# Two-layer cross-attention with image-prompt tokens and cosine weighting

A Trainium2 kernel in Tile, and a series of changes to it. Each change is traced through the code, then its result is given.

The kernel runs 16 turns (4 batches of 4 query tiles), each in 5 groups of 4 heads, and every group passes 8 stops. Layer-0 score tiles come from `ep`, 8 slots of `e0`. Layer-1 score tiles come from `e1p`, 6 slots of `e1`, and in the last group and the closing loop from `ep`. The TensorEngine work is kept in program order, while the deques `late`, `proj`, `l1`, `ew` and `wait_pv` spread projections, layer-1 steps, exponentials and value products over the stops. Scores reach SBUF from two `sc` tiles of PSUM, and their maxima are broadcast through DRAM before the Scalar engine takes the exponentials. Tracked dependencies and slot releases order the engines.

## The inputs

The reference program's inputs, by name, type and shape:

~~~text
x: float32 [4, 512, 320]
ctx_2048: float32 [4, 1024, 512]
fside_S_0: float32 [512]
L0_xattn_W_q: float32 [320, 320]
L0_xattn_W_k: float32 [512, 320]
L0_xattn_W_v: float32 [512, 320]
L0_xattn_W_k_ip: float32 [512, 320]
L0_xattn_W_v_ip: float32 [512, 320]
L0_xattn_W_out: float32 [320, 320]
L0_xattn_b_out: float32 [320]
L1_xattn_Wq: float32 [320, 320]
L1_xattn_Wk: float32 [320, 512]
L1_xattn_Wv: float32 [320, 512]
L1_xattn_Wk_ip: float32 [320, 512]
L1_xattn_Wv_ip: float32 [320, 512]
L1_xattn_Wo: float32 [320, 320]
L1_xattn_bo: float32 [320]
~~~

## The kernel

This version passes the check below.

~~~python
from collections import deque
from contextlib import ExitStack
import numpy as np
import concourse.bacc as bacc
import concourse.bass as bass
import concourse.tile as tile
from concourse import mybir
from concourse._compat import with_exitstack
from concourse.bass_utils import run_bass_kernel_spmd
from concourse.masks import make_identity
F32 = mybir.dt.float32
AF = mybir.ActivationFunctionType
ALU = mybir.AluOpType
AX = mybir.AxisListType
PSUM = bass.MemoryType.PSUM
DRAM = bass.MemoryType.DRAM
P = 128
B, S, C = 4, 512, 320
T, E = 1024, 512
H, D = 20, 16
NIP = 4
NTXT0 = T - NIP
NTXT1 = 77
ST = S // P
TT = T // P
EC = E // P
CK = ((0, 128), (128, 128), (256, 64))
NC = len(CK)
HG = H // 4
TURNS = [(b, s) for b in range(B) for s in range(ST)]
NP = H // 2
NQ = ST * HG
QT = 256
V0W = D + NIP + 1
V1W = D + 1
V1P = H * V1W + 15
V1Q = 4 * V1W + 15
EH = E // 2
WIN = EH + V0W
TH = TT // 2
NEVER = -1e30
ZW = 32
ATTN_SCALE = 0.25
SEM_SCALE = 0.5
EPS2 = 1e-24
@with_exitstack
def xattn_pair(ctx_stack: ExitStack, tc: tile.TileContext, a: dict, out: bass.AP):
    nc = tc.nc
    def pool(name, bufs, **kw):
        return ctx_stack.enter_context(tc.tile_pool(name=name, bufs=bufs, **kw))
    cst = pool("cst", 1)
    big = pool("big", 1)
    wts = pool("wts", 2)
    ep = pool("ep", 8)
    e1p = pool("e1p", 6)
    st2 = pool("st2", 2)
    st3 = pool("st3", 3)
    dr = pool("dr", 3, space=DRAM)
    ps_sc = pool("ps_sc", 2, space=PSUM)
    ps_qs = pool("ps_qs", 1, space=PSUM)
    ps_tp = pool("ps_tp", 1, space=PSUM)
    def mm(out, lhsT, rhs, start, stop, on=False):
        tc.keep_in_program_order(nc.tensor.matmul(out, lhsT=lhsT, rhs=rhs, start=start, stop=stop, skip_group_check=on))
    def tr(out, in_, ident):
        tc.keep_in_program_order(nc.tensor.transpose(out, in_, ident))
    ending = [False]
    idle = [True]
    turn_of = [0]
    def tp(name):
        turn_of[0] += 1
        if idle[0] and turn_of[0] % 4:
            return ps_qs.tile([P, 512], F32, tag=f"qs{turn_of[0] % 4 - 1}", name=name)
        return ps_tp.tile([P, 512], F32, tag="tp", name=name)
    copies = [0]
    def evac(o, i):
        copies[0] += 1
        if copies[0] % 2:
            nc.vector.tensor_copy(o, i)
        else:
            nc.scalar.copy(o, i)
    ident = cst.tile([P, P], F32, name="ident")
    make_identity(nc, ident)
    kq = [cst.tile([P, T], F32, name=f"kq{l}") for l in range(2)]
    qq = [cst.tile([P, P], F32, name=f"qq{l}") for l in range(2)]
    zz = [cst.tile([P, ZW], F32, name=f"zz{l}") for l in range(2)]
    xv = {n: cst.tile([P, TH, V0W + EH + V0W], F32, name=f"xv_{n}") for n in ("11", "21", "t3", "t4")}
    xs = {n: cst.tile([P, TH, EH], F32, name=f"xs_{n}") for n in ("22", "t1", "t2")}
    own = cst.tile([H * NIP, H, D], F32, name="own")
    mask = cst.tile([P, TT + 1], F32, name="mask")
    last = cst.tile([P, 2], F32, name="last")
    drop = cst.tile([P, 1], F32, name="drop")
    wq = [cst.tile([P, NC, C], F32, name=f"wq{i}") for i in range(2)]
    wo0 = cst.tile([P, NC, C], F32, name="wo0")
    wo1 = cst.tile([P, NC, C], F32, name="wo1")
    bo = [cst.tile([P, C], F32, name=f"bo{i}") for i in range(2)]
    spat = cst.tile([P, ST], F32, name="spat")
    def load_chunks(t, name):
        for c, (c0, n) in enumerate(CK):
            nc.sync.dma_start(t[:n, c, :], a[name][c0 : c0 + n, :])
    def load_x(b, s, ns, pl, tag):
        t = pl.tile([P, ns, C], F32, tag=tag, name=f"{tag}_{b}_{s}")
        nc.sync.dma_start(t, a["x"][b, s * P : (s + ns) * P, :].rearrange("(t p) c -> p t c", p=P))
        return t
    recent = []
    def load_w(b, *names):
        for k, t in recent:
            if k == (b, names):
                return t
        t = wts.tile([P, EC, C + NIP], F32, tag="w", name=f"{'_'.join(names)}_{b}_{len(recent)}_{turn_of[0]}")
        for i, name in enumerate(names):
            src = a[name].rearrange("(n p) c -> p n c", p=P)
            if len(names) == 1:
                nc.sync.dma_start(t[:, :, 0:C], src)
            else:
                nc.sync.dma_start(t[:, :, i * 64 : i * 64 + 64], src[:, :, 2 * P : C])
        if names == ("L0_xattn_W_v",):
            nc.gpsimd.tensor_copy(t[:, :, C:], ipnT[:, :, b * NIP : (b + 1) * NIP])
        recent.append(((b, names), t))
        del recent[:-2]
        return t
    for w in (*wq, wo0, wo1):
        nc.vector.memset(w[64:, NC - 1, :], 0.0)
    load_chunks(wq[0], "L0_xattn_W_q")
    nc.scalar.dma_start(bo[0], a["L0_xattn_b_out"].partition_broadcast(P))
    for l in range(2):
        nc.vector.memset(zz[l], 0.0)
    nc.gpsimd.memset(last, 1.0)
    nc.gpsimd.memset(last[:, 1:2], -1.0)
    nc.gpsimd.affine_select(out=last, in_=last, compare_op=ALU.is_ge, fill=0.0, base=P - NIP - 1,
                            pattern=[[0, 2]], channel_multiplier=-1)
    nc.gpsimd.memset(drop, 0.0)
    nc.gpsimd.affine_select(out=drop, in_=drop, compare_op=ALU.is_ge, fill=NEVER, base=P - NIP - 1,
                            pattern=[[0, 1]], channel_multiplier=-1)
    for n in ("21", "t4"):
        nc.gpsimd.memset(xv[n], 0.0)
    nc.gpsimd.memset(xs["22"], 0.0)
    nc.gpsimd.memset(mask, 1.0)
    nc.gpsimd.affine_select(out=mask[:, 0:1], in_=mask[:, 0:1], compare_op=ALU.is_ge, fill=0.0, base=NTXT1 - 1,
                            pattern=[[0, 1]], channel_multiplier=-1)
    nc.gpsimd.affine_select(out=mask[:, 1:2], in_=mask[:, 1:2], compare_op=ALU.is_ge, fill=0.0, base=-NTXT1,
                            pattern=[[0, 1]], channel_multiplier=1)
    nc.gpsimd.memset(own, 1.0)
    nc.gpsimd.affine_select(out=own, in_=own, compare_op=ALU.is_ge, fill=0.0, base=0,
                            pattern=[[-NIP, H], [0, D]], channel_multiplier=1)
    nc.gpsimd.affine_select(out=own, in_=own, compare_op=ALU.is_ge, fill=0.0, base=NIP - 1,
                            pattern=[[NIP, H], [0, D]], channel_multiplier=-1)
    ipnT = cst.tile([P, EC, B * NIP], F32, name="ipnT")
    def normalised_ip():
        ipraw = st2.tile([B * NIP, E], F32, tag="pc", name="ipraw")
        for b in range(B):
            nc.scalar.dma_start(ipraw[b * NIP : (b + 1) * NIP, :], a["ctx_2048"][b, NTXT0:T, :])
        ipsq = st2.tile([B * NIP, E], F32, tag="pc", name="ipsq")
        ipn = cst.tile([B * NIP, 1], F32, name="ipn")
        nc.scalar.activation(ipsq, ipraw, AF.Square, accum_out=ipn)
        nc.vector.tensor_scalar(ipn, ipn, EPS2, None, ALU.max)
        ipl = cst.tile([B * NIP, 1], F32, name="ipl")
        nc.scalar.activation(ipl, ipn, AF.Sqrt)
        ipr = cst.tile([B * NIP, 1], F32, name="ipr")
        nc.vector.reciprocal(ipr, ipl)
        nc.vector.tensor_scalar(ipsq, ipraw, ipr, None, ALU.mult)
        pt = tp("pt_ipn")
        for e in range(EC):
            tr(pt[:, e * 16 : (e + 1) * 16], ipsq[:, e * P : (e + 1) * P], ident[:16, :16])
        nc.vector.tensor_copy(ipnT.rearrange("p e n -> p (e n)"), pt[:, 0 : EC * 16])
    class Batch:
        pass
    def zero_below(t):
        nc.gpsimd.memset(t[64:, NC - 1, :], 0.0)
        return t
    def transposed_x(src, ns, name, tag):
        n = ns * P
        t = zero_below(big.tile([P, NC, n], F32, tag=tag, name=name))
        def part(chunks):
            pt = tp(f"pt_{name}_{chunks[0]}")
            for k, c in enumerate(chunks):
                c0, m = CK[c]
                for j in range(ns):
                    tr(pt[:m, k * n + j * P : k * n + (j + 1) * P], src[:, j, c0 : c0 + m], ident)
            k = len([c for c in chunks if c < NC - 1])
            if k:
                evac(t[:, 0:k, :], pt[:, 0 : k * n].rearrange("p (c s) -> p c s", c=k))
            if NC - 1 in chunks:
                evac(t[:64, NC - 1, :], pt[:64, k * n : (k + 1) * n])
        return t, [lambda c=c: part(c) for c in (((0, 1), (2,)) if ns == 2 else ((0, 1, 2),))]
    def queries(t, ns, w, dst, name, tag):
        n = ns * P
        o = st2.tile([P, NC, n], F32, tag=tag, name=f"qs_{name}")
        def part(chunks):
            pt = tp(f"pt_{name}_{chunks[0]}")
            for k, c in enumerate(chunks):
                c0, m = CK[c]
                for i in range(NC):
                    mm(pt[:m, k * n : (k + 1) * n], w[:, i, c0 : c0 + m], t[:, i, :], i == 0, i == NC - 1)
            k = len([c for c in chunks if c < NC - 1])
            if k:
                nc.vector.tensor_scalar(o[:, 0:k, :], pt[:, 0 : k * n].rearrange("p (c s) -> p c s", c=k), ATTN_SCALE, None,
                                        ALU.mult)
            if NC - 1 in chunks:
                nc.vector.tensor_scalar(o[:64, NC - 1, :], pt[:64, k * n : (k + 1) * n], ATTN_SCALE, None, ALU.mult)
                nc.sync.dma_start(dst[0 : 2 * P, :].rearrange("(c p) s -> p c s", p=P), o[:, 0:2, :])
                nc.sync.dma_start(dst[2 * P : C, :], o[:64, NC - 1, :])
        return [lambda c=c: part(c) for c in (((0, 1), (2,)) if ns == 2 else ((0, 1, 2),))]
    def projections(b):
        z = Batch()
        z.kd = [dr.tile([C, T], F32, tag=f"k{l}", name=f"kd{l}_{b}") for l in range(2)]
        z.v0d = dr.tile([P, TT, H * V0W], F32, tag="v0", name=f"v0d_{b}")
        z.v1d = dr.tile([P, TT + 1, V1P], F32, tag="v1", name=f"v1d_{b}")
        z.q0d = dr.tile([C, S], F32, tag="q0", name=f"q0d_{b}")
        z.q1d = {}
        z.td = [dr.tile([P, TH, EH], F32, tag=f"t{i}", name=f"td{i}_{b}") for i in range(4)]
        z.xr = {}
        steps = []
        def quarter(n):
            tiles = (n, n + TH)
            box = {}
            def buffer(tag, shape):
                pl = big if b else ep if tag == "raw" else e1p
                return pl.tile(shape, F32, tag=tag if b else {"raw": "e0", "cT": "e1"}[tag], name=f"{tag}_{b}_{n}")
            def load():
                box["raw"] = buffer("raw", [P, 2, E])
                for i, t in enumerate(tiles):
                    nc.sync.dma_start(box["raw"][:, i, :], a["ctx_2048"][b, t * P : (t + 1) * P, :])
                box["cT"] = buffer("cT", [P, EC, QT])
            def turn(half):
                if half == 0:
                    load()
                pt = tp(f"pt_cT_{b}_{n}_{half}")
                for e in range(2):
                    ee = 2 * half + e
                    for i in range(2):
                        tr(pt[:, e * QT + i * P : e * QT + (i + 1) * P], box["raw"][:, i, ee * P : (ee + 1) * P], ident)
                evac(box["cT"][:, 2 * half : 2 * half + 2, :].rearrange("p e t -> p (e t)"), pt)
            def sums():
                x = [[box["raw"][:, i, k * EH : (k + 1) * EH] for k in range(2)] for i in range(2)]
                t = [st2.tile([P, 2, EH], F32, tag="vst", name=f"sums{k}_{b}_{n}") for k in range(2)]
                (t1, t2), (t3, t4) = [(u[:, 0, :], u[:, 1, :]) for u in t]
                one, minus = (last[:, 0:1], last[:, 1:2]) if n == TH - 1 else (1.0, -1.0)
                nc.vector.tensor_tensor(t1, x[0][1], x[0][0], ALU.subtract)
                nc.vector.scalar_tensor_tensor(t2, x[1][1], one, t1, ALU.mult, ALU.subtract)
                nc.vector.scalar_tensor_tensor(t3, x[1][1], minus, x[0][1], ALU.mult, ALU.add)
                nc.vector.scalar_tensor_tensor(t4, x[1][0], one, t2, ALU.mult, ALU.subtract)
                for i in range(4):
                    nc.sync.dma_start(z.td[i][:, n, :], t[i // 2][:, i % 2, :])
            def key_parts(l):
                if l == 0:
                    m = QT if n < TH - 1 else QT - NIP
                    return (("L0_xattn_W_k", 0, m),) + ((("L0_xattn_W_k_ip", m, QT),) if m < QT else ())
                m = 0 if n else NTXT1
                return ((("L1_xattn_Wk", 0, m),) if m > 0 else ()) + (("L1_xattn_Wk_ip", m, QT),)
            def keys(l):
                pt = tp(f"pt_k{l}_{b}_{n}")
                for name, lo, hi in key_parts(l):
                    w = load_w(b, name)
                    for i in range(2):
                        for e in range(EC):
                            mm(pt[:, i * QT + lo : i * QT + hi], w[:, e, i * P : (i + 1) * P], box["cT"][:, e, lo:hi],
                               e == 0, e == EC - 1)
                kst = st2.tile([P, 2, QT], F32, tag="kst", name=f"kst{l}_{b}_{n}")
                evac(kst.rearrange("p c t -> p (c t)"), pt)
                for i, t in enumerate(tiles):
                    nc.sync.dma_start(z.kd[l][0 : 2 * P, t * P : (t + 1) * P].rearrange("(c p) t -> p c t", p=P),
                                      kst[:, :, i * P : (i + 1) * P])
            def last_keys():
                pt = tp(f"pt_k_{b}_{n}")
                cuts = sorted({x for l in range(2) for part in key_parts(l) for x in part[1:]})
                for lo, hi in zip(cuts, cuts[1:]):
                    names = [next(w for w, x, y in key_parts(l) if x <= lo < y) for l in range(2)]
                    w = load_w(b, *names)
                    for e in range(EC):
                        mm(pt[:, lo:hi], w[:, e, 0:P], box["cT"][:, e, lo:hi], e == 0, e == EC - 1)
                kst = st2.tile([P, QT], F32, tag="kst", name=f"kst_{b}_{n}")
                evac(kst, pt[:, 0:QT])
                for l in range(2):
                    for i, t in enumerate(tiles):
                        nc.sync.dma_start(z.kd[l][2 * P : C, t * P : (t + 1) * P],
                                          kst[64 * l : 64 * l + 64, i * P : (i + 1) * P])
            def values0(i):
                t = tiles[i]
                w = load_w(b, "L0_xattn_W_v")
                pt = tp(f"pt_v0_{b}_{t}")
                for e in range(EC):
                    mm(pt[:, 0 : C + NIP], box["cT"][:, e, i * P : (i + 1) * P], w[:, e, :], e == 0, e == EC - 1)
                v = st2.tile([P, H, V0W], F32, tag="vst", name=f"v0_{b}_{t}")
                nc.gpsimd.memset(v[:, :, V0W - 1 : V0W], 1.0)
                nc.scalar.copy(v[:, :, 0:D], pt[:, 0:C].rearrange("p (h d) -> p h d", h=H))
                nc.vector.tensor_copy(v[:, :, D : D + NIP], pt[:, C : C + NIP].unsqueeze(1).to_broadcast([P, H, NIP]))
                nc.sync.dma_start(z.v0d[:, t, :], v.rearrange("p h w -> p (h w)"))
            def values1(t, src, w):
                pt = tp(f"pt_v1_{b}_{t}")
                for e in range(EC):
                    mm(pt[:, 0:C], src[:, e, :], w[:, e, 0:C], e == 0, e == EC - 1)
                v = st2.tile([P, V1P], F32, tag="vst", name=f"v1_{b}_{t}")
                heads = v[:, 0 : H * V1W].rearrange("p (h w) -> p h w", h=H)
                nc.gpsimd.memset(v[:, H * V1W : V1P], 0.0)
                nc.gpsimd.tensor_copy(heads[:, :, D], mask[:, t : t + 1].to_broadcast([P, H]))
                evac(heads[:, :, 0:D], pt[:, 0:C].rearrange("p (h d) -> p h d", h=H))
                nc.sync.dma_start(z.v1d[:, t, :], v)
            def values1_first(i):
                w = load_w(b, ("L1_xattn_Wv", "L1_xattn_Wv_ip")[i])
                m = big.tile([P, EC, P], F32, tag="raw", name=f"ctx_{b}_{i}")
                nc.gpsimd.memset(m, 0.0)
                lo, hi = ((0, NTXT1), (NTXT1, P))[i]
                nc.gpsimd.tensor_copy(m[:, :, lo:hi], box["cT"][:, :, lo:hi])
                values1(i, m, w)
            def values1_tile(i):
                t = tiles[i]
                values1(t + 1, box["cT"][:, :, i * P : (i + 1) * P], load_w(b, "L1_xattn_Wv_ip"))
            def values_ip():
                w = load_w(b, "L0_xattn_W_v_ip")
                z.vip = st2.tile([H * NIP, C], F32, tag="vip", name=f"vip_{b}")
                rep = big.tile([P, EC, H, NIP], F32, tag="xin", name=f"iprep_{b}")
                nc.gpsimd.tensor_copy(rep, box["cT"][:, :, QT - NIP : QT].unsqueeze(2).to_broadcast([P, EC, H, NIP]))
                pt = tp(f"pt_vip_{b}")
                for e in range(EC):
                    mm(pt[: H * NIP, 0:C], rep[:, e].rearrange("p h n -> p (h n)"), w[:, e, 0:C], e == 0, e == EC - 1)
                nc.vector.tensor_tensor(z.vip, pt[: H * NIP, 0:C], own.rearrange("p h d -> p (h d)"), ALU.mult)
            v1 = [lambda: values1_tile(0), lambda: values1_tile(1)]
            if n == 0:
                v1[0:1] = [lambda: values1_first(0), lambda: values1_first(1)]
            return [[lambda: turn(0), lambda: (turn(1), sums())], [lambda: keys(0)], [last_keys],
                    [lambda: values0(0), lambda: values0(1)], [values_ip] if n == 3 else [], [lambda: keys(1)], v1]
        def query_steps(s):
            hold = {}
            def first():
                t, hold["x"] = transposed_x(load_x(b, s, 2, big, "xin"), 2, f"xT0_{b}_{s}", "raw")
                hold["q"] = queries(t, 2, wq[0], z.q0d[:, s * P : (s + 2) * P], f"q0_{b}_{s}", "kst")
                hold["x"][0]()
            return [first, lambda: hold["x"][1](), lambda: hold["q"][0](), lambda: hold["q"][1]()]
        quarters = [quarter(n) for n in range(4)]
        q0 = query_steps(0) + query_steps(2)
        if b:
            return z, [f for kinds in quarters for kind in kinds for f in kind] + q0
        turns, keys0, last_k, v0, vip, keys1, v1 = [[f for kind in kinds for f in kind] for kinds in zip(*quarters)]
        return z, (turns, keys0 + last_k + q0, v0 + vip, keys1 + v1)
    G = [(turn, g) for turn in range(len(TURNS)) for g in range(HG)]
    stops = [0]
    late = deque()
    proj = deque()
    l1 = deque()
    wait_pv = deque()
    ew = deque()
    def load_quad(l, z, turn, g):
        s = TURNS[turn][1]
        q = z.q1d[turn] if l else z.q0d[:, s * P : (s + 1) * P]
        for r in range(4):
            c = 64 * g + D * r
            nc.sync.dma_start(qq[l][32 * r : 32 * r + D, :], q[c : c + D, :])
            nc.sync.dma_start(kq[l][32 * r : 32 * r + D, :], z.kd[l][c : c + D, :])
    def fill(l, c, m, name):
        pl, tag = (e1p, "e1") if l and not ending[0] else (ep, "e0")
        ps = [ps_sc.tile([P, 2, 512], F32, tag="sc", name=f"sc{name}_{c}_{i}") for i in range(2)]
        for j in range(TH):
            t = (TH * c + j) * P
            for r in range(4):
                mm(ps[r // 2][:, r % 2, j * P : (j + 1) * P], kq[l][32 * r : 32 * r + D, t : t + P],
                   qq[l][32 * r : 32 * r + D, :], True, True)
        lo, hi = (0, TH - c) if l == 0 else (1 - c, TH)
        e = []
        for i in range(2):
            e.append(pl.tile([P, 2, TH, P], F32, tag=tag, name=f"e{name}_{c}_{i}"))
            nc.scalar.copy(e[i].rearrange("p h t s -> p (h t s)"), ps[i].rearrange("p h n -> p (h n)"))
            nc.vector.tensor_reduce(m[:, c, 2 * i : 2 * i + 2, :],
                                    ps[i][:, :, lo * P : hi * P].rearrange("p h (t s) -> p h s t", s=P), AX.X, ALU.max)
        return e
    def spread(l, kinds, name):
        zt = st2.tile([P, ZW], F32, tag="zt", name=f"zt{name}")
        nc.vector.transpose(zt, zz[l])
        zd = dr.tile([4 * kinds, P], F32, tag=f"z{l}", name=f"zd{name}")
        for k in range(P // ZW):
            nc.sync.dma_start(zd[:, ZW * k : ZW * (k + 1)], zt[ZW * k : ZW * k + 4 * kinds, :])
        return zd
    def later(n, steps):
        ew.extend((stops[0] + n, f) for f in steps)
    def layer1(turn):
        b, s = TURNS[turn]
        z = zs[b]
        e1, ms, vq, box = {}, {}, {}, {}
        def name_of(g):
            return f"1_{turn}_{g}"
        def do_fill(g, c):
            if c and wait_pv and not ending[0]:
                while ew:
                    ew.popleft()[1]()
                wait_pv.popleft()[1]()
            if c == 0:
                ms[g] = big.tile([P, 2, 4, P], F32, tag="m1", name=f"m{name_of(g)}")
            e1[g, c] = fill(1, c, ms[g], name_of(g))
            if c == 0:
                vq[g] = st2.tile([P, TT + 1, V1Q], F32, tag="v1q", name=f"v1q_{turn}_{g}")
                nc.sync.dma_start(vq[g], z.v1d[:, :, g * 4 * V1W : g * 4 * V1W + V1Q])
            else:
                nc.vector.tensor_tensor(ms[g][:, 0], ms[g][:, 0], ms[g][:, 1], ALU.max)
                if g + 1 < HG:
                    load_quad(1, z, turn, g + 1)
        def do_max(g):
            m, name = ms.pop(g), name_of(g)
            ps = ps_sc.tile([P, 4, 2, P], F32, tag="sc", name=f"mx{name}")
            for h in range(4):
                tr(ps[:, h, 0, :], e1[g, 0][h // 2][:, h % 2, 0, :], ident)
                tr(ps[:, h, 1, :], m[:, 0, h, :], ident)
            of4 = ps.rearrange("p h k t -> p h (k t)")
            nc.vector.tensor_reduce(zz[1][:, 0:4], of4[:, :, NTXT1:], AX.X, ALU.max, negate=True)
            nc.vector.tensor_reduce(zz[1][:, 4:8], of4[:, :, 0:NTXT1], AX.X, ALU.max, negate=True)
            zd = spread(1, 2, name)
            bc = big.tile([P, 2, 4, P], F32, tag="bc1", name=f"bc{name}")
            ip, text = [zd[4 * k : 4 * k + 4, :] for k in range(2)]
            nc.sync.dma_start(bc[:, 1], ip.partition_broadcast(P))
            nc.sync.dma_start(bc[NTXT1:, 0], ip.partition_broadcast(P - NTXT1))
            nc.sync.dma_start(bc[0:NTXT1, 0], text.partition_broadcast(NTXT1))
            def do_exp(i, c):
                e = e1[g, c][i]
                own_bc = [bc[:, k, 2 * i : 2 * i + 2, :] for k in range(2)]
                eng = nc.gpsimd if i else nc.vector
                if c == 0:
                    nc.vector.tensor_tensor(e[:, :, 0, :], e[:, :, 0, :], own_bc[0], ALU.add)
                    eng.tensor_tensor(e[:, :, 1:, :], e[:, :, 1:, :], own_bc[1].unsqueeze(2).to_broadcast([P, 2, TH - 1, P]),
                                      ALU.add)
                else:
                    eng.tensor_tensor(e, e, own_bc[1].unsqueeze(2).to_broadcast([P, 2, TH, P]), ALU.add)
                flat = e.rearrange("p h t s -> p (h t s)")
                nc.scalar.activation(flat, flat, AF.Exp)
            later(1, [lambda i=i, c=c: do_exp(i, c) for c in range(2) for i in range(2)])
            wait_pv.append((stops[0] + 4, lambda: do_pv(g)))
        def do_pv(g):
            v, name = vq.pop(g), name_of(g)
            e = [e1.pop((g, c)) for c in range(2)]
            pv = tp(f"pv{name}")
            for r in range(4):
                mm(pv[32 * r : 32 * r + 32, P : 2 * P], v[:, 0, r * V1W : r * V1W + 32], e[0][r // 2][:, r % 2, 0, :],
                   True, True)
            for t in range(TT):
                for r in range(4):
                    mm(pv[32 * r : 32 * r + 32, 0:P], v[:, t + 1, r * V1W : r * V1W + 32],
                       e[t // TH][r // 2][:, r % 2, t % TH, :], t == 0, t == TT - 1)
            pc = st2.tile([P, 2 * P], F32, tag="pc", name=f"pc{name}")
            nc.scalar.copy(pc, pv[:, 0 : 2 * P])
            late.append(lambda: normalise(g, pc))
        def normalise(g, pc):
            if "oT" not in box:
                box["oT"] = zero_below(big.tile([P, NC, P], F32, tag="oT1", name=f"oT1_{turn}"))
            oT, name = box["oT"], name_of(g)
            d = big.tile([P, 2 * P], F32, tag="den", name=f"den{name}")
            nc.vector.stream_shuffle(d, pc, [D] * 32)
            nc.vector.reciprocal(d, d)
            nc.gpsimd.tensor_tensor(d, pc, d, ALU.mult)
            o = big.tile([P, P], F32, tag="oq", name=f"oq{name}")
            nc.gpsimd.tensor_tensor(o, d[:, 0:P], d[:, P:], ALU.add)
            for r in range(4):
                lo = 64 * (g % 2) + D * r
                nc.sync.dma_start(oT[lo : lo + D, g // 2, :], o[32 * r : 32 * r + D, :])
            if g == HG - 1:
                late.extend([lambda: None] * 2 + [lambda: project(oT)])
        def project(oT):
            pt = tp(f"pt_y1_{turn}")
            for c in range(NC):
                mm(pt[:, 0:C], oT[:, c, :], wo1[:, c, :], c == 0, c == NC - 1)
            y = big.tile([P, C], F32, tag="y", name=f"y1_{turn}")
            nc.vector.tensor_tensor(y, pt[:, 0:C], z.xr[turn][:, 0, :], ALU.add)
            nc.sync.dma_start(out[b, s * P : (s + 1) * P, :], y)
        z.q1d[turn] = dr.tile([C, P], F32, tag="q1", name=f"q1d_{turn}")
        t, (x_part,) = transposed_x(z.xr[turn], 1, f"xT1_{turn}", "xT1")
        (q_part,) = queries(t, 1, wq[1], z.q1d[turn], f"q1_{turn}", "qst")
        def second():
            q_part()
            zx = z.xr[turn][:, 0, :]
            nc.gpsimd.tensor_tensor(zx, zx, bo[1], ALU.add)
        def start():
            l1.append((lambda: load_quad(1, z, turn, 0), True))
            for g in range(HG):
                l1.extend([(lambda g=g: do_fill(g, 0), False), (lambda g=g: do_fill(g, 1), False),
                           (lambda g=g: do_max(g), False)])
            l1_free()
        late.extend([x_part, second, start])
    def l1_free():
        while l1 and l1[0][1]:
            l1.popleft()[0]()
    def l1_step():
        if l1:
            l1.popleft()[0]()
            l1_free()
    def values_step():
        if wait_pv and wait_pv[0][0] <= stops[0]:
            wait_pv.popleft()[1]()
    zs = {}
    es, ms, state = {}, {}, {}
    def of(turn):
        if turn not in state:
            state[turn] = {
                "pv": st2.tile([P, H, V0W], F32, tag="pv", name=f"pv0_{turn}"),
                "ss": st2.tile([P, H, 2], F32, tag="ss", name=f"ss0_{turn}"),
                "ips": st2.tile([P, H, NIP], F32, tag="ips", name=f"ips0_{turn}"),
            }
        return state[turn]
    def fill0(gi, c):
        if gi >= len(G):
            return
        name = f"0_{gi}"
        if c == 0:
            ms[gi] = big.tile([P, 2, 4, P], F32, tag="m0", name=f"m{name}")
        e = fill(0, c, ms[gi], name)
        for i in range(2):
            es[gi, i, c] = e[i]
        if c:
            m = ms[gi]
            nc.vector.tensor_tensor(m[:, 0], m[:, 0], m[:, 1], ALU.max)
            for i in range(2):
                x = m[:, 0, 2 * i : 2 * i + 2, :]
                nc.vector.scalar_tensor_tensor(x, x, drop[:, 0:1], e[i][:, :, TH - 1, :], ALU.add, ALU.max)
            if gi + 1 < len(G):
                turn, g = G[gi + 1]
                load_quad(0, zs[TURNS[turn][0]], turn, g)
    def max0(gi):
        if gi >= len(G):
            return
        turn, g = G[gi]
        name, m = f"0_{gi}", ms.pop(gi)
        pt = tp(f"mx{name}").rearrange("p (h t) -> p h t", h=4)
        for h in range(4):
            tr(pt[:, h, :], m[:, 0, h, :], ident)
        nc.vector.tensor_reduce(zz[0][:, 0:4], pt[:, :, 0 : P - NIP], AX.X, ALU.max, negate=True)
        nc.vector.tensor_copy(of(turn)["ips"][:, 4 * g : 4 * g + 4, :], pt[:, :, P - NIP :])
        zd = spread(0, 1, name)
        bc = big.tile([P, 4, P], F32, tag="bc0", name=f"bc{name}")
        nc.sync.dma_start(bc, zd.partition_broadcast(P))
        def do_exp(i, c):
            e, mine = es[gi, i, c], bc[:, 2 * i : 2 * i + 2, :]
            if c == 0:
                nc.vector.tensor_tensor(e, e, mine.unsqueeze(2).to_broadcast([P, 2, TH, P]), ALU.add)
            else:
                nc.vector.scalar_tensor_tensor(e[:, :, TH - 1, :], e[:, :, TH - 1, :], drop[:, 0:1], mine, ALU.add, ALU.add)
                nc.gpsimd.tensor_tensor(e[:, :, 0 : TH - 1, :], e[:, :, 0 : TH - 1, :],
                                        mine.unsqueeze(2).to_broadcast([P, 2, TH - 1, P]), ALU.add)
            flat = e.rearrange("p h t s -> p (h t s)")
            nc.scalar.activation(flat, flat, AF.Exp)
            if c == 0:
                nc.gpsimd.tensor_tensor(e[:, 1], e[:, 1], e[:, 0], ALU.subtract)
        later(1, [lambda i=i, c=c: do_exp(i, c) for i in range(2) for c in range(2)])
    WINDOWS = {"11": (0, V0W + WIN), "21": (V0W, V0W + WIN), "t3": (0, WIN), "t4": (0, WIN)}
    def load_block(n, b):
        src = a["ctx_2048"][b].rearrange("(t p) e -> p t e", p=P)
        if n in ("t1", "t2", "t3", "t4"):
            t = xv[n][:, :, V0W : V0W + EH] if n in xv else xs[n]
            nc.sync.dma_start(t, zs[b].td[int(n[1]) - 1])
            return
        t = xv[n][:, :, V0W : V0W + EH] if n in xv else xs[n]
        i, k = int(n[0]) - 1, int(n[1]) - 1
        src = src[:, i * TH : (i + 1) * TH, k * EH : (k + 1) * EH]
        if i:
            nc.sync.dma_start(t[:, 0 : TH - 1, :], src[:, 0 : TH - 1, :])
            nc.sync.dma_start(t[: P - NIP, TH - 1, :], src[: P - NIP, TH - 1, :])
        else:
            nc.sync.dma_start(t, src)
    def window(gi, i, n):
        if gi < len(G):
            turn, g = G[gi]
            b, t0 = TURNS[turn][0], 0 if n in ("11", "t3") else TH
            for k in {"11": (0, 1), "21": (0,)}.get(n, (1,)):
                h, lo = 4 * g + 2 * i + k, 0 if k else V0W + EH
                nc.sync.dma_start(xv[n][:, :, lo : lo + V0W], zs[b].v0d[:, t0 : t0 + TH, h * V0W : (h + 1) * V0W])
    class Unit:
        def __init__(self, gi, i):
            self.gi, self.i, self.name = gi, i, f"{gi}_{i}"
            turn, g = G[gi]
            self.b, self.w, self.h = TURNS[turn][0], of(turn), 4 * g + 2 * i
            self.next = (gi + i, 1 - i)
            self.final = i == 1 and gi + 1 < len(G) and TURNS[G[gi + 1][0]][0] != self.b
            self.bank = [f"qs{(2 * gi + i + k) % 3}" for k in range(3)]
            self.v1, self.c1, self.v2, self.c2 = slice(0, V0W), slice(V0W, WIN), slice(EH, WIN), slice(0, EH)
        def e(self, block):
            return es[self.gi, self.i, int(block[1]) - 1][:, int(block[0]) - 1]
        def psum(self, k):
            return ps_qs.tile([P, 512], F32, tag=self.bank[k], name=f"b{k}_{self.name}")
        def product(self, out, block, n, start):
            l = self.s2 if block == "s2" else self.e(block)
            for t in range(TH):
                if n in xv:
                    lo, hi = WINDOWS[n]
                    o, r = out[:, 0 : hi - lo], xv[n][:, t, lo:hi]
                else:
                    o, r = out, xs[n][:, t, :]
                mm(o, l[:, t, :], r, start and t == 0, t == TH - 1, not start)
            if self.final:
                load_block(n, self.b + 1)
            if n in xv:
                window(*self.next, n)
        def sum2(self):
            self.s2 = st2.tile([P, TH, P], F32, tag="s2", name=f"s2_{self.name}")
            nc.gpsimd.tensor_tensor(self.s2, self.e("21"), self.e("22"), ALU.add)
        def square(self, x, r, k):
            junk = big.tile([P, EH], F32, tag="junk", name=f"junk{r}{k}_{self.name}")
            nc.scalar.activation(junk, x, AF.Square, accum_out=self.w["ss"][:, self.h + r, k : k + 1])
        def add_square(self, x, y, r, k):
            c = st2.tile([P, EH], F32, tag="c", name=f"c{r}{k}_{self.name}")
            nc.vector.tensor_tensor(c, x, y, ALU.add)
            self.square(c, r, k)
        def values(self, r):
            return self.w["pv"][:, self.h + r, :]
        def part0(self):
            self.b1, self.b2 = self.psum(0), self.psum(1)
            self.product(self.b1, "11", "11", True)
            p1 = big.tile([P, WIN], F32, tag="p1", name=f"p1_{self.name}")
            nc.scalar.copy(p1, self.b1[:, V0W : V0W + WIN])
            nc.gpsimd.tensor_tensor(self.e("11"), self.e("11"), self.s2, ALU.add)
            self.product(self.b2, "12", "21", True)
            nc.gpsimd.tensor_tensor(self.e("12"), self.e("12"), self.s2, ALU.subtract)
            self.add_square(self.b2[:, self.c2], p1[:, self.c2], 0, 0)
            nc.vector.tensor_tensor(self.values(0), self.b2[:, self.v2], p1[:, self.v2], ALU.add)
        def part1(self):
            self.b3 = self.psum(2)[:, 0:EH]
            self.product(self.b3, "11", "t1", True)
            self.p5 = big.tile([P, EH], F32, tag="p5", name=f"p5_{self.name}")
            nc.vector.tensor_copy(self.p5, self.b3)
            self.product(self.b1[:, self.c1], "s2", "t2", False)
            self.u = big.tile([P, EH], F32, tag="u", name=f"u_{self.name}")
            nc.scalar.copy(self.u, self.b1[:, self.c1])
        def part2(self):
            self.product(self.b3, "12", "22", False)
            self.add_square(self.b3, self.u, 0, 1)
            self.product(self.b1, "21", "t3", False)
            self.add_square(self.b1[:, self.c1], self.p5, 1, 1)
        def part3(self):
            self.product(self.b1, "22", "t4", False)
            self.square(self.b1[:, self.c1], 1, 0)
            nc.vector.tensor_copy(self.values(1), self.b1[:, self.v1])
    def finish(turn):
        b, s = TURNS[turn]
        w, z, name = state.pop(turn), zs[b], f"0_{turn}"
        def small(tag, shape):
            return (st2 if tag in ("pT", "oT") else big).tile(shape, F32, tag=tag, name=f"{tag}_{name}")
        def wide(t, n=NIP):
            return t.unsqueeze(2).to_broadcast([P, H, n])
        z.xr[turn] = xr = load_x(b, s, 1, st3, "xr")
        nc.gpsimd.tensor_tensor(xr, xr, bo[0].unsqueeze(1).to_broadcast([P, 1, C]), ALU.add)
        pv, ss, ips = w["pv"], w["ss"], w["ips"]
        r = small("r", [P, H])
        nc.vector.reciprocal(r, pv[:, :, V0W - 1])
        o = small("o", [P, H, D])
        nc.vector.tensor_tensor(o, pv[:, :, 0:D], wide(r, D), ALU.mult)
        sem = small("sem", [P, H, NIP])
        nc.vector.tensor_tensor(sem, pv[:, :, D : D + NIP], wide(r), ALU.mult)
        n2 = small("n2", [P, H])
        nc.vector.tensor_tensor(n2, ss[:, :, 0], ss[:, :, 1], ALU.add)
        nc.vector.tensor_tensor(n2, n2, r, ALU.mult)
        nc.vector.tensor_tensor(n2, n2, r, ALU.mult)
        nc.vector.tensor_scalar(n2, n2, EPS2, None, ALU.max)
        n1 = small("n1", [P, H])
        nc.scalar.activation(n1, n2, AF.Sqrt)
        rn = small("rn", [P, H])
        nc.vector.reciprocal(rn, n1)
        nc.vector.tensor_tensor(sem, sem, wide(rn), ALU.mult)
        pe = small("pe", [P, H, NIP])
        nc.vector.scalar_tensor_tensor(pe, sem, SEM_SCALE, ips, ALU.mult, ALU.add)
        mx = small("mx", [P, H])
        nc.vector.tensor_reduce(mx, pe, AX.X, ALU.max)
        nc.vector.tensor_tensor(pe, pe, wide(mx), ALU.subtract)
        nc.scalar.activation(pe, pe, AF.Exp)
        sums = small("sums", [P, H])
        nc.vector.tensor_reduce(sums, pe, AX.X, ALU.add)
        re = small("re", [P, H])
        nc.vector.reciprocal(re, sums)
        nc.vector.tensor_scalar(re, re, spat[:, s : s + 1], None, ALU.mult)
        nc.vector.tensor_tensor(pe, pe, wide(re), ALU.mult)
        of2, box = o.rearrange("p h d -> p (h d)"), {}
        def turn_ip():
            pt = tp(f"pt_p_{name}")
            tr(pt[: H * NIP, 0:P], pe.rearrange("p h n -> p (h n)"), ident)
            box["pT"] = small("pT", [H * NIP, P])
            nc.vector.tensor_copy(box["pT"], pt[: H * NIP, 0:P])
        def add_ip():
            pt = tp(f"pt_ip_{name}")
            mm(pt[:, 0:C], box["pT"], z.vip, True, True)
            nc.vector.tensor_tensor(of2, pt[:, 0:C], of2, ALU.add)
        def turn_out():
            pt = tp(f"pt_o_{name}")
            for c, (c0, n) in enumerate(CK):
                tr(pt[:n, c * P : (c + 1) * P], of2[:, c0 : c0 + n], ident)
            box["oT"] = zero_below(small("oT", [P, NC, P]))
            nc.vector.tensor_copy(box["oT"][:, 0:2].rearrange("p c s -> p (c s)"), pt[:, 0 : 2 * P])
            nc.vector.tensor_copy(box["oT"][:64, 2, :], pt[:64, 2 * P : 3 * P])
        def multiply():
            pt = tp(f"pt_y_{name}")
            for c in range(NC):
                mm(pt[:, 0:C], box["oT"][:, c, :], wo0[:, c, :], c == 0, c == NC - 1)
            nc.vector.tensor_tensor(xr[:, 0, :], pt[:, 0:C], xr[:, 0, :], ALU.add)
            layer1(turn)
        late.extend([lambda: None] * 2 + [turn_ip, add_ip, turn_out, multiply])
    z, (turns, scores, layer0, rest) = projections(0)
    zs[0] = z
    for f in turns:
        f()
    normalised_ip()
    for f in scores:
        f()
    load_quad(0, z, 0, 0)
    for f in layer0[:4]:
        f()
    load_chunks(wo0, "L0_xattn_W_out")
    load_chunks(wq[1], "L1_xattn_Wq")
    load_chunks(wo1, "L1_xattn_Wo")
    nc.sync.dma_start(bo[1], a["L1_xattn_bo"].partition_broadcast(P))
    nc.sync.dma_start(spat, a["fside_S_0"].rearrange("(t p) -> p t", p=P))
    fill0(0, 0)
    for f in layer0[4:6]:
        f()
    fill0(0, 1)
    for n in ("11", "21", "t1", "t2", "22", "t3", "t4"):
        load_block(n, 0)
    for f in layer0[6:]:
        f()
    max0(0)
    for n in xv:
        window(0, 0, n)
    proj.extend(rest)
    while ew:
        ew.popleft()[1]()
    idle[0] = False
    def end_stop():
        stops[0] += 1
        for _ in range(2):
            if ew and ew[0][0] <= stops[0]:
                ew.popleft()[1]()
    def item():
        for q in (late, proj):
            if q:
                q.popleft()()
                break
    def stop(gi, k):
        item()
        if k == 3:
            max0(gi + 1)
        if k < 2:
            fill0(gi + 1, k)
        if k in ((0, 1, 3, 4, 5, 7) if ending[0] else (4, 5, 7)):
            l1_step()
        if k in (4, 6) or ending[0]:
            values_step()
        end_stop()
    units = {}
    def ahead(gi, i):
        if gi < len(G):
            units[gi, i] = Unit(gi, i)
            units[gi, i].sum2()
    ahead(0, 0)
    for gi, (turn, g) in enumerate(G):
        b, s = TURNS[turn]
        n = gi % NQ
        ending[0] = gi == len(G) - 1
        if n == 1 and b + 1 < B:
            zs[b + 1], steps = projections(b + 1)
            proj.extend(steps)
        if n == NQ - 2:
            while proj:
                proj.popleft()()
        for i in range(2):
            u = units.pop((gi, i))
            for k, part in enumerate((u.part0, u.part1, u.part2, u.part3)):
                part()
                stop(gi, 4 * i + k)
                if k == 2:
                    ahead(gi + i, 1 - i)
            for c in range(2):
                es.pop((gi, i, c))
        if g == HG - 1:
            finish(turn)
    idle[0] = True
    while late or l1 or wait_pv:
        if late:
            late.popleft()()
        l1_step()
        values_step()
        end_stop()
_INS = [
    "x", "ctx_2048", "fside_S_0",
    "L0_xattn_W_q", "L0_xattn_W_k", "L0_xattn_W_v", "L0_xattn_W_k_ip", "L0_xattn_W_v_ip", "L0_xattn_W_out",
    "L0_xattn_b_out",
    "L1_xattn_Wq", "L1_xattn_Wk", "L1_xattn_Wv", "L1_xattn_Wk_ip", "L1_xattn_Wv_ip", "L1_xattn_Wo", "L1_xattn_bo",
]
def kernel(**inputs):
    nc = bacc.Bacc("TRN2", target_bir_lowering=False, num_devices=1)
    arrays, aps = {}, {}
    for name in _INS:
        v = np.asarray(inputs[name])
        if name.startswith("L1_xattn_W"):
            v = v.T
        v = np.ascontiguousarray(v)
        arrays[f"in_{name}_dram"] = v
        aps[name] = nc.dram_tensor(f"in_{name}_dram", v.shape, mybir.dt.from_np(v.dtype), kind="ExternalInput").ap()
    out = nc.dram_tensor("out_dram", (B, S, C), F32, kind="ExternalOutput").ap()
    with tile.TileContext(nc) as tc:
        xattn_pair(tc, aps, out)
    r = run_bass_kernel_spmd(nc, [arrays], core_ids=[0])
    return r.results[0]["out_dram"]
~~~

## The check

Each version is built for the chip and then run in the instruction-level simulator with its race detector on. The run must end, and the outputs must be finite and agree with the reference within bounds. A version can fail by a data race (a PSUM bank conflict among them), a semaphore race, a deadlock, NaN or inf, wrong values, a read of memory that it has not written, or a refusal by the build. The simulator fills memory that was never written with NaN and refuses most reads of bytes that still belong to an earlier tile. Tile gives a tile its slot at its first write; tiles of one tag take their slots in the order in which the code first writes them, while other ready work may be reordered; a deadlock over slots is found when the kernel is built.

## Change 1, to the kernel above

~~~diff
--- before.py
+++ after.py
@@ -63,7 +63,6 @@
         tc.keep_in_program_order(nc.tensor.matmul(out, lhsT=lhsT, rhs=rhs, start=start, stop=stop, skip_group_check=on))
     def tr(out, in_, ident):
         tc.keep_in_program_order(nc.tensor.transpose(out, in_, ident))
-    ending = [False]
     idle = [True]
     turn_of = [0]
     def tp(name):
@@ -347,7 +346,7 @@
             nc.sync.dma_start(qq[l][32 * r : 32 * r + D, :], q[c : c + D, :])
             nc.sync.dma_start(kq[l][32 * r : 32 * r + D, :], z.kd[l][c : c + D, :])
     def fill(l, c, m, name):
-        pl, tag = (e1p, "e1") if l and not ending[0] else (ep, "e0")
+        pl, tag = (e1p, "e1") if l and not idle[0] else (ep, "e0")
         ps = [ps_sc.tile([P, 2, 512], F32, tag="sc", name=f"sc{name}_{c}_{i}") for i in range(2)]
         for j in range(TH):
             t = (TH * c + j) * P
@@ -378,10 +377,6 @@
         def name_of(g):
             return f"1_{turn}_{g}"
         def do_fill(g, c):
-            if c and wait_pv and not ending[0]:
-                while ew:
-                    ew.popleft()[1]()
-                wait_pv.popleft()[1]()
             if c == 0:
                 ms[g] = big.tile([P, 2, 4, P], F32, tag="m1", name=f"m{name_of(g)}")
             e1[g, c] = fill(1, c, ms[g], name_of(g))
@@ -730,9 +725,9 @@
             max0(gi + 1)
         if k < 2:
             fill0(gi + 1, k)
-        if k in ((0, 1, 3, 4, 5, 7) if ending[0] else (4, 5, 7)):
+        elif k in (4, 5, 7):
             l1_step()
-        if k in (4, 6) or ending[0]:
+        if k in (4, 6):
             values_step()
         end_stop()
     units = {}
@@ -744,7 +739,6 @@
     for gi, (turn, g) in enumerate(G):
         b, s = TURNS[turn]
         n = gi % NQ
-        ending[0] = gi == len(G) - 1
         if n == 1 and b + 1 < B:
             zs[b + 1], steps = projections(b + 1)
             proj.extend(steps)
~~~

The change removes `ending` and the early `do_pv` in `do_fill`, selects the pool in `fill` by `idle`, and runs the last group's layer-1 steps at the ordinary rate. Two things are to be checked: whether each `do_pv` frees its `e1` tiles before tensor work that depends on their slots, and whether the layer-1 groups left to the closing loop find free `e0` slots.

Layer 1 takes three steps per group, at `k in (4, 5, 7)`, and fifteen per turn. `start` runs at `k` 0 or 1 of the second group after `finish`, with the previous fifteen spent, so `do_fill(g, 0)`, `do_fill(g, 1)` and `do_max(g)` fall at 4, 5 and 7. `do_max(g)` queues `do_pv(g)` for four stops later, and `values_step` issues it at the next `k` 4, after `do_fill(g + 1, 0)` and before `do_fill(g + 1, 1)`. Four plus two tiles fill six `e1` slots, and `do_pv(g)` precedes the fill that needs two back. Its four `do_exp` steps went at two earlier `end_stop` calls.

The closing loop is left `do_pv(3)` and group 4 of turn 14, and turn 15. `idle[0]` gives their fills the eight `e0` slots, whose layer-0 readers were all issued earlier. Turn 14's `do_pv(3)` and `do_pv(4)` come before turn 15's first fill, and in turn 15 `do_pv(g)` falls in the iteration of `do_fill(g + 2, 0)`. Groups g and g + 1 hold eight slots. That fill's products go into the two `sc` tiles, and the next tensor work is `do_pv(g)`, which needs no `sc` and frees four slots.

Verdict: it passes the check.

Result: the version passed the check.

## Change 2, on top of change 1

~~~diff
--- before.py
+++ after.py
@@ -356,7 +356,7 @@
         lo, hi = (0, TH - c) if l == 0 else (1 - c, TH)
         e = []
         for i in range(2):
-            e.append(pl.tile([P, 2, TH, P], F32, tag=tag, name=f"e{name}_{c}_{i}"))
+            e.append(pl.tile([P, 2, TH, P], F32, tag=f"e{l}", name=f"e{name}_{c}_{i}"))
             nc.scalar.copy(e[i].rearrange("p h t s -> p (h t s)"), ps[i].rearrange("p h n -> p (h n)"))
             nc.vector.tensor_reduce(m[:, c, 2 * i : 2 * i + 2, :],
                                     ps[i][:, :, lo * P : hi * P].rearrange("p h (t s) -> p h s t", s=P), AX.X, ALU.max)
@@ -377,6 +377,10 @@
         def name_of(g):
             return f"1_{turn}_{g}"
         def do_fill(g, c):
+            if c and wait_pv and not idle[0]:
+                while ew:
+                    ew.popleft()[1]()
+                wait_pv.popleft()[1]()
             if c == 0:
                 ms[g] = big.tile([P, 2, 4, P], F32, tag="m1", name=f"m{name_of(g)}")
             e1[g, c] = fill(1, c, ms[g], name_of(g))
~~~

The change names the score tiles' tag `e{l}` while `pl` still follows `idle`, and has `do_fill` issue a pending `do_pv` before its second half until `idle` is set. Two things are to be checked: whether every pool and tag pair that `fill` now creates fits in SBUF, and whether the `do_exp` steps of a group all precede its early `do_pv`.

`fill` picks `ep` for layer 1 once `idle[0]` is set, and the tile call passes `tag=f"e{l}"`. `idle[0]` is set to True after the group loop, and turn 15's layer 1 begins only there, from the `multiply` step that `finish` puts in `late`. So `ep` serves two tags, `e0` and `e1`, with 8 buffers each, while `e1p` keeps its own `e1` with 6. A score tile is 2·4·128·4 = 4096 bytes per partition, so `ep` grows from 32 to 64 KiB.

Per partition `cst` takes 59.625 KiB, `big` 36.875, `wts` 10.125, `ep` 64 and `e1p` 24, together 194.625. `st2` asks for 2 × 19.9375 = 39.875, which makes 234.5. The Trainium skill's page "SBUF — State Buffer" leaves 208 KiB, so `st2` cannot be placed.

The order of the exponentials is right. `do_max` queues four `do_exp` steps before it appends `do_pv`, and `while ew:` issues them all before `wait_pv.popleft()[1]()`. The memory sum alone makes the build refuse.

Verdict: the build refuses it.

Result: the version was refused by the build.

~~~text
ValueError: Not enough space for pool "st2" with 39.875 kb per partition, max_allocated=0 in MemoryType.SB. There was 13.21875 kb per partition left
  Pool allocated at kernel.py:50
  line 788, in kernel: xattn_pair(tc, aps, out)
~~~

## Change 3, to the kernel above

~~~diff
--- before.py
+++ after.py
@@ -347,7 +347,7 @@
             nc.sync.dma_start(qq[l][32 * r : 32 * r + D, :], q[c : c + D, :])
             nc.sync.dma_start(kq[l][32 * r : 32 * r + D, :], z.kd[l][c : c + D, :])
     def fill(l, c, m, name):
-        pl, tag = (e1p, "e1") if l and not ending[0] else (ep, "e0")
+        pl, tag = (e1p, "e1") if l and not idle[0] else (ep, "e0")
         ps = [ps_sc.tile([P, 2, 512], F32, tag="sc", name=f"sc{name}_{c}_{i}") for i in range(2)]
         for j in range(TH):
             t = (TH * c + j) * P
~~~

The change makes `fill` choose between `e1p` and `ep` for layer 1 by `idle` instead of `ending`, leaving the last group's step schedule as it was. Two things are to be checked: whether six `e1` slots suffice for the last group's fills before `do_pv` releases any, and whether the `sc` tile of `do_max` can be had without a `do_pv` later in tensor order.

Turn 14's layer-1 groups 0 to 2 are stepped in groups 76 to 78, at `k` 4, 5 and 7. `do_max(2)` runs at stop 631 and queues `do_pv(2)` for 635. In group 79 `ending[0]` is True, so `do_fill(3, 0)` falls at 632, `do_fill(3, 1)` at 633 and `do_max(3)` at 635. `idle[0]` is still False there, so both fills take `e1`. Group 2 holds four slots and `do_fill(3, 0)` takes the last two. `do_fill(3, 1)` finds none, and its early `do_pv` is barred by `not ending[0]`.

The products of `do_fill(3, 1)` occupy both `sc` slots, and the `nc.scalar.copy` that drains them waits for `e1`. At 635 `stop` calls `l1_step` before `values_step`, so the transposes of `do_max(3)` stand before `do_pv(2)`, and `mm` and `tr` keep program order. The `mx` tile waits for `sc`, `sc` waits for `e1`, `e1` waits for `do_pv(2)`, and `do_pv(2)` waits behind the transposes into `mx`. The circle is closed: a deadlock.

Verdict: it deadlocks.

Result: the version deadlocked.

~~~text
DeadlockException: Deadlock detected!
Tile oT1_15_31734 (needed by I-31735, InstMemset from kernel.py::168) is waiting for a slot of tag 'oT1' of pool 'big' (bufs=1); all of that tag's slots are held by oT1_14_30504.
Tile v1q_14_4_31196 (needed by I-31197, InstDMACopy from kernel.py::390) is waiting for a slot of tag 'v1q' of pool 'st2' (bufs=2); all of that tag's slots are held by v1q_14_2_30791, v1q_14_3_30996.
Tile e1_14_3_1_0_31033 (needed by I-31034, InstTensorCopy from kernel.py::361) is waiting for a slot of tag 'e1' of pool 'e1p' (bufs=6); all of that tag's slots are held by e1_14_2_0_0_30785, e1_14_2_0_1_30788, e1_14_2_1_0_30879, e1_14_2_1_1_30882, e1_14_3_0_0_30990, e1_14_3_0_1_30993.
[cut]
~~~

## Change 4, on top of change 1

~~~diff
--- before.py
+++ after.py
@@ -377,6 +377,10 @@
         def name_of(g):
             return f"1_{turn}_{g}"
         def do_fill(g, c):
+            if c and wait_pv and not idle[0]:
+                while ew:
+                    ew.popleft()[1]()
+                wait_pv.popleft()[1]()
             if c == 0:
                 ms[g] = big.tile([P, 2, 4, P], F32, tag="m1", name=f"m{name_of(g)}")
             e1[g, c] = fill(1, c, ms[g], name_of(g))
@@ -397,7 +401,7 @@
             nc.vector.tensor_reduce(zz[1][:, 0:4], of4[:, :, NTXT1:], AX.X, ALU.max, negate=True)
             nc.vector.tensor_reduce(zz[1][:, 4:8], of4[:, :, 0:NTXT1], AX.X, ALU.max, negate=True)
             zd = spread(1, 2, name)
-            bc = big.tile([P, 2, 4, P], F32, tag="bc1", name=f"bc{name}")
+            bc = st2.tile([P, 2, 4, P], F32, tag="bc1", name=f"bc{name}")
             ip, text = [zd[4 * k : 4 * k + 4, :] for k in range(2)]
             nc.sync.dma_start(bc[:, 1], ip.partition_broadcast(P))
             nc.sync.dma_start(bc[NTXT1:, 0], ip.partition_broadcast(P - NTXT1))
~~~

The change has `do_fill` issue a pending `do_pv` before its second half until `idle` is set, and moves `bc1` from `big` to the two-buffer pool `st2`. Two things are to be checked: whether the second `bc1` buffer fits in SBUF beside the other pools, and whether the exponentials of a group are all issued before its `do_pv` reads the tiles.

`bc1` is `[P, 2, 4, P]` in F32, 2·4·128·4 = 4096 bytes per partition. In `big`, opened with one buffer, it cost 4 KiB; in `st2`, opened with two, it costs 8. `big` falls from 36.875 to 32.875 KiB, and `st2` rises from 39.875 to 47.875.

The SBUF pools before `st3` then take 59.625 (`cst`), 32.875 (`big`), 10.125 (`wts`), 32 (`ep`), 24 (`e1p`) and 47.875 (`st2`), together 206.5 KiB. `st3` holds three `xr` tiles of 320·4 = 1280 bytes, 3.75 KiB, which makes 210.25. The Trainium skill's page "SBUF — State Buffer" gives 224 KiB less 16 KiB of descriptor scratch, 208. The version it starts from needs 206.25, so the extra 4 KiB exceed the room, and the last SBUF pool, `st3`, has no place.

The exponentials are in order. `do_max(g)` queues its four `do_exp` steps before it appends `do_pv(g)`, and `while ew:` empties that queue before the pop from `wait_pv`. The build refuses for space alone.

Verdict: the build refuses it.

Result: the version was refused by the build.

~~~text
ValueError: Not enough space for pool "st3" with 3.75 kb per partition, max_allocated=0 in MemoryType.SB. There was 1.34375 kb per partition left
  Pool allocated at kernel.py:50
  line 788, in kernel: xattn_pair(tc, aps, out)
~~~

## Change 5, on top of change 1

~~~diff
--- before.py
+++ after.py
@@ -346,7 +346,7 @@
             nc.sync.dma_start(qq[l][32 * r : 32 * r + D, :], q[c : c + D, :])
             nc.sync.dma_start(kq[l][32 * r : 32 * r + D, :], z.kd[l][c : c + D, :])
     def fill(l, c, m, name):
-        pl, tag = (e1p, "e1") if l and not idle[0] else (ep, "e0")
+        pl = e1p if l else ep
         ps = [ps_sc.tile([P, 2, 512], F32, tag="sc", name=f"sc{name}_{c}_{i}") for i in range(2)]
         for j in range(TH):
             t = (TH * c + j) * P
@@ -356,7 +356,7 @@
         lo, hi = (0, TH - c) if l == 0 else (1 - c, TH)
         e = []
         for i in range(2):
-            e.append(pl.tile([P, 2, TH, P], F32, tag=tag, name=f"e{name}_{c}_{i}"))
+            e.append(pl.tile([P, 2, TH, P], F32, tag=f"e{l}", name=f"e{name}_{c}_{i}"))
             nc.scalar.copy(e[i].rearrange("p h t s -> p (h t s)"), ps[i].rearrange("p h n -> p (h n)"))
             nc.vector.tensor_reduce(m[:, c, 2 * i : 2 * i + 2, :],
                                     ps[i][:, :, lo * P : hi * P].rearrange("p h (t s) -> p h s t", s=P), AX.X, ALU.max)
~~~

The change makes every layer-1 score tile come from `e1p` under tag `e1`, in the closing loop as well, and every layer-0 one from `ep` under `e0`. Two things are to be checked: whether in the closing loop the `sc` tile of `do_max` is freed without waiting for a later `do_pv`, and whether the tiles of `cT` leave `e1` before layer 1 needs them.

Turn 14's layer-1 groups 0 to 3 are stepped in groups 76 to 79, at `k` 4, 5 and 7, so `do_max(3)` runs at stop 639 and `do_pv(3)` is due at 643. The closing loop starts at 640 and takes one `l1_step` per iteration: `do_fill(4, 0)` at 640, `do_fill(4, 1)` at 641, `do_max(4)` at 642. `values_step` reaches `do_pv(3)` only at 643. With `pl = e1p if l else ep` all of these tiles share six `e1` slots. Group 3 holds four, `do_fill(4, 0)` takes two, and `do_fill(4, 1)` finds none.

Its products hold both `sc` slots until their copies get `e1`. The `mx` tile of `do_max(4)` needs an `sc` slot, and its transposes precede `do_pv(3)` in the fixed tensor order. So `mx` waits for `sc`, `sc` for `e1`, `e1` for `do_pv(3)`, and `do_pv(3)` for `mx`: a deadlock.

The `cT` tiles play no part. Batch 0's four are last read by the thirteen `rest` steps, popped at stops 0 to 12, while layer 1 first fills in group 6.

Verdict: it deadlocks.

Result: the version deadlocked.

~~~text
DeadlockException: Deadlock detected!
Tile oT1_15_31734 (needed by I-31735, InstMemset from kernel.py::167) is waiting for a slot of tag 'oT1' of pool 'big' (bufs=1); all of that tag's slots are held by oT1_14_30504.
Tile v1q_15_0_31492 (needed by I-31493, InstDMACopy from kernel.py::385) is waiting for a slot of tag 'v1q' of pool 'st2' (bufs=2); all of that tag's slots are held by v1q_14_3_31059, v1q_14_4_31263.
Tile mx1_14_4_31298 (needed by I-31299, InstMatmult from kernel.py::65) is waiting for a slot of tag 'sc' of pool 'ps_sc' (bufs=2); all of that tag's slots are held by sc1_14_4_1_0_31269, sc1_14_4_1_1_31270.
[cut]
~~~

## Change 6, to the kernel above

~~~diff
--- before.py
+++ after.py
@@ -378,7 +378,7 @@
         def name_of(g):
             return f"1_{turn}_{g}"
         def do_fill(g, c):
-            if c and wait_pv and not ending[0]:
+            if c and wait_pv and not idle[0]:
                 while ew:
                     ew.popleft()[1]()
                 wait_pv.popleft()[1]()
~~~

The change tests `idle` instead of `ending` in `do_fill`, so a pending `do_pv` is also issued before the second half of a fill during the last group. Two things are to be checked: whether draining `ew` there issues every `do_exp` that the early `do_pv` needs, and whether the last group's layer-1 fills obtain `e0` slots while layer-0 tiles are still read.

`do_max(2)` of turn 14 runs at stop 631 and queues four `do_exp` steps. `end_stop` issues two after 631 and two after 632, so all precede `do_fill(3, 1)` at 633, which now issues `do_pv(2)`. `do_max(3)` at 635 queues four more, issued after 635 and 636, and `do_fill(4, 1)` at 637 issues `do_pv(3)`. `while ew:` would issue any remaining step before the pop, so each `do_pv` reads finished exponentials through tracked dependencies.

In group 79 `fill0(gi + 1, k)` returns at once, so that group's four layer-0 tiles are the last in `e0`. The other four slots held group 78's tiles, whose products stand earlier in tensor order; `do_fill(3, 0)` and `do_fill(3, 1)` take them. `do_fill(4, 0)`, at `k` 4, takes the two slots that unit 0 finished reading in `part3`. `do_fill(4, 1)` follows `do_pv(3)`, which frees four. `do_pv(4)` precedes turn 15's fills; there eight slots hold two groups, and `do_pv(0)` comes directly after `do_fill(2, 0)`, before any further use of `sc`.

Verdict: it passes the check.

Result: the version passed the check.
